# A change to a kernel

A Trainium2 kernel in raw Bass. Each change is traced through the code before it is run; then its result is given, and at the end why.

## The inputs

From the reference program:

~~~python
kernel_name = 'mk_pixart_resid_d2_seqx_r4_0a0f34'
~~~

The reference program's inputs, by name, type and shape:

~~~text
x: float32 [8, 256, 256]
ctx_1024: float32 [8, 120, 256]
condB_tau: float32 [8]
fside_BxS2_0: float32 [8, 120]
L0_xcond_Wq: float32 [256, 256]
L0_xcond_bq: float32 [256]
L0_xcond_Wk: float32 [256, 256]
L0_xcond_bk: float32 [256]
L0_xcond_Wv: float32 [256, 256]
L0_xcond_bv: float32 [256]
L0_xcond_Wo: float32 [256, 256]
L0_xcond_bo: float32 [256]
L0_ffn_ln1_g: float32 [256]
L0_ffn_ln1_b: float32 [256]
L0_ffn_ln2_g: float32 [256]
L0_ffn_ln2_b: float32 [256]
L0_ffn_wq: float32 [256, 256]
L0_ffn_bq: float32 [256]
L0_ffn_wk: float32 [256, 256]
L0_ffn_bk: float32 [256]
L0_ffn_wv: float32 [256, 256]
L0_ffn_bv: float32 [256]
L0_ffn_wo: float32 [256, 256]
L0_ffn_bo: float32 [256]
L0_ffn_gate_w: float32 [256, 8]
L0_ffn_gate_b: float32 [8]
L0_ffn_w1: float32 [8, 256, 1024]
L0_ffn_b1: float32 [8, 1024]
L0_ffn_w2: float32 [8, 1024, 256]
L0_ffn_b2: float32 [8, 256]
L1_xcond_Wq: float32 [256, 256]
L1_xcond_bq: float32 [256]
L1_xcond_Wk: float32 [256, 256]
L1_xcond_bk: float32 [256]
L1_xcond_Wv: float32 [256, 256]
L1_xcond_bv: float32 [256]
L1_xcond_Wo: float32 [256, 256]
L1_xcond_bo: float32 [256]
L1_ffn_Wc: float32 [256, 32, 4]
L1_ffn_bc: float32 [32, 4]
L1_ffn_W1: float32 [32, 4, 256, 32]
L1_ffn_b1: float32 [32, 4, 32]
L1_ffn_W2: float32 [32, 4, 256, 32]
L1_ffn_b2: float32 [32, 4, 256]
~~~

## The kernel

This version passes the check below. Parts that the changes do not touch are left out, as marked.

~~~python
from contextlib import ExitStack
import concourse.bass as bass
from concourse import mybir
from concourse.alu_op_type import AluOpType as ALU
F32 = mybir.dt.float32
BF = mybir.dt.bfloat16
I32 = mybir.dt.int32
U32 = mybir.dt.uint32
ACT = mybir.ActivationFunctionType
AX = mybir.AxisListType
NT = 16
NB = 8
CK = 120
CK2 = 2 * CK
CAP = 2048
NTILE = 23
EPS = 1e-5
QP = (0, 0, 0, 1, 1, 2)
KP = (0, 1, 2, 0, 1, 0)
T_KEYS = ((-3.01, -2.92, -2.8), (), (-3.03, -2.92, -2.8))
T_VALUES = -1.2
T_CROSS = (-3.7, -3.4, -2.95, -2.75, -2.5, -2.25)
T_SELF = (-3.95, -3.63, -3.61, -3.13, -2.78, -2.58, -2.33, -2.15)
EARLY = ((0, 0.213, 0.9), (0, 0.213, 0.9), (0, 0.35, 0.95))
T_MAX = ((-1.75, -0.312), (-1.57, -0.55), (-1.75, -0.312))
T_PROJECT = ((1.44, 1.57, 1.82, 2.56), (1.28, 1.36, 1.49, 1.66), (1.4, 1.5, 1.65, 2.03))
# ... lines 27 to 33 stand in the diff
T_WEIGHTS = (13.3, 13.5, 14.1, 14.3, 15.1, 15.3, 16.05)
V_BQ, V_BK = (0, 4, 8), (2, 6, 10)
V_G1, V_B1, V_G2, V_B2 = 12, 14, 16, 18
V_TAU, V_BC, V_BM1, V_BF1, V_GB = 20, 28, 29, 61, 125
C_DESC, C_K128, C_J, C_TIE, C_TRI, C_BASE, C_E, C_P, C_TOK = 0, 8, 24, 47, 79, 143, 151, 159, 160
def layer(n):
    return n // NB
def cross(n):
    return layer(n) != 1
def units(n):
    return 4 if cross(n) else 8
def place(n, u):
    hg = u if cross(n) else u // 2
    js = range(4) if cross(n) else (2 * (u % 2), 2 * (u % 2) + 1)
    return [(hg // 2, hg % 2, j) for j in js]
def pipeline(first, count, others):
# ... lines 50 to 52 left out
    def task(times, *segments):
        tasks.append([times, list(segments), 0])
    for n in range(first, first + count):
# ... lines 56 to 59 left out
        if cross(n):
# ... lines 61 to 63 left out
            task(at(T_CROSS), [("na", n, 0)], [("nb", n, 0)], [("zt", n)], [("qp", n)], [("qs", n)], [("qd", n), ("of", n)])
        else:
            task(at(T_SELF), [("na", n, 0)], [("nb", n, 1)], [("nb", n, 0)], [("zt", n)], [("qp", n)],
# ... lines 67 to 69 left out
        for qt in range(2):
            for u in range(per):
                segments.append(([("mh", n, 0)] if qt and u == 0 else []) + [("mx", n, qt * per + u)])
        segments += [[("mh", n, 1)], [("mt", n)]]
        task(at(even(2 * per + 3, *T_MAX[L])), *segments)
        task(at(T_PROJECT[L]), [("p0", n)], [("ps", n)], [("p1", n)], [("p2", n)])
        if L == 1:
            task(at(T_AFTER), [("xy", n), ("na", n, 2)], [("nb", n, 2), ("hs", n)], [("gt", n)], [("gl", n)], [("gr", n)],
                 [("gs", n)])
        if L == 2:
            task(at(T_FRONT), [("na", n, 3)], [("nb", n, 3)], [("ft", n)], [("fw", n)], [("fm", n)], [("fp", n)])
    for times, segments in others:
        task(times, *segments)
    tasks.sort(key=lambda t: t[0][0])
    out = []
    def sides(now):
        for t in tasks:
            times, segments, done = t
            while done < len(segments) and now >= times[min(done, len(times) - 1)]:
                out.extend(segments[done])
                done += 1
            t[2] = done
    for k in range(-60, 0):
        sides(k / 10)
    for n in range(first, first + count):
        m, U = n - first, units(n)
        for h in range(2 * U):
            if h % 2 == 0:
                out.append(("sc", n, h // 2))
            elif cross(n) and h > 1 or h % 4 == 1 and h > 1:
                out.append(("pv", n, h // 2 - 1))
            elif h == 1 and m and not cross(n - 1):
                out.append(("pv", n - 1, units(n - 1) - 1))
            sides(m + (h + 1) / (2 * U))
        if cross(n) or n + 1 == first + count:
            out.append(("pv", n, U - 1))
    for k in range(48):
        sides(count + k / 8)
    for t in tasks:
# ... lines 109 to 114 stand in the diff
        (T_LOADS, [[("ld", i)] for i in range(6)]),
        ((NB + 2.5,), [[("w3",)]]),
        (T_WEIGHTS, [[("ew", k)] for k in range(7)])])
    out += [("cnt",), ("fe", 0), ("fe", 1), ("fe", 2), ("ro", 0), ("fi", 0), ("ro", 1), ("own",)]
    for j in range(NTILE):
        out.append(("be", j))
        if j + 2 < NTILE:
            out.append(("ro", j + 2))
        if j + 1 < NTILE:
            out.append(("fi", j + 1))
        out.append(("se", j))
        if j in EARLY_KEYS:
            n = EARLY_KEYS[j]
            out += [("kp", n), ("ks", n), ("kr", n), ("kd", n)]
    out += [("a2",), ("tb", 2)]
    others = [([(0, 0.2, 0.9, b)[min(b, 3)] + t for t in (T_BEFORE[0], T_SUM.get(b, T_BEFORE[1]))], [[("bg", b)], [("ba", b)]])
# ... lines 131 to 141 stand in the diff
    for t in range(NT):
        if t + 1 < NT:
            out += [("tu", 2 * t + 2), ("tu", 2 * t + 3)]
        out.append(("cm", t))
    return out
STEPS = order()
def ordinals():
    no = {}
    for what, *key in STEPS:
        of = no.setdefault(what, {})
        of[tuple(key)] = len(of) + 1
    return no
# ... lines 154 to 159 stand in the diff
        users = list(users)
        for k, (step, left) in enumerate(users):
            self.of[step] = k % size
            self.free[step] = users[k - size][1] if k >= size else None
def bank_users():
    for what, *key in STEPS:
        s = (what, *key)
        if what in ("zt", "mx", "mt", "p1", "p2", "gt", "vp"):
            yield s, ({"zt": "z_turned", "mx": "max_done", "mt": "max_turned", "p1": "o_scaled", "p2": "resid",
                       "gt": "g_turned", "vp": "v_done"}[what], NO[what][tuple(key)])
        elif what in ("qp", "kp"):
            yield s, ("split_f", SPLIT[s] + 1)
        elif what == "gl":
            yield s, ("gate", 7 * (key[0] - 8) + 1)
        elif what == "gr":
            yield s, ("rank", 5 * (key[0] - 8) + 2)
        elif what == "ft":
            yield s, ("f_turned", 2 * (key[0] - 16) + 1)
        elif what == "fw":
            yield s, ("perm0", key[0] - 15)
        elif what == "fp":
            yield s, ("perm_turned", key[0] - 15)
        elif what == "cnt":
            yield s, ("rows_of", 1)
        elif what == "ro":
            yield s, ("zt_done", NO["ro"][tuple(key)])
        elif what == "e1":
            yield s, ("up", key[0] + 1)
        elif what == "e2":
            yield s, ("down", 8 * key[0] + key[1] + 1)
        elif what == "tu":
            yield s, ("turned_b" if key[0] % 2 else "turned_a", key[0] // 2 + 1)
SPLIT = {s: k for k, s in enumerate(s for s in STEPS if s[0] in ("qp", "kp"))}
UNIT = {s[1:]: k for k, s in enumerate(s for s in STEPS if s[0] == "sc")}
BANKS = Ring(3, bank_users())
def score_users():
    for what, *key in STEPS:
        s = (what, *key)
        if what == "sc":
            yield s, (("exp", UNIT[tuple(key)] + 1),)
# ... lines 200 to 206 stand in the diff
NORM = {s[1:]: k for k, s in enumerate(s for s in STEPS if s[0] == "na")}
NORMS = list(NORM)
HT = Ring(2, [(s, ("logits", s[1] - 7) if s[0] == "gt" else ("choice", s[1] - 15)) for s in STEPS if s[0] in ("gt", "ft")])
class Gate:
    def __init__(self, engine, sems):
        self.engine, self.sems, self.passed = engine, sems, {}
    def wait_ge(self, name, value):
        if self.passed.get(name, 0) < value:
            self.engine.wait_ge(self.sems[name], value)
            self.passed[name] = value
    def free(self, signal):
        if signal is not None:
            self.wait_ge(*signal)
# ... lines 220 to 222 left out
def key_slot(n):
    if cross(n):
        return n % NB // 2 % (4 if n < 16 else 3)
    return n % 4
def key_uses():
    sent, rows, before, last = {}, {}, {}, {}
    ns, nr = [0] * 4, [0] * 4
    for what, *key in STEPS:
        if what == "kd":
            n, k = key[0], key_slot(key[0])
# ... lines 233 to 235 left out
            before[n] = last.get((n < 16, k))
            last[n < 16, k] = n + 1 if cross(n) else n
    return sent, rows, before
KEY_SENT, KEY_ROWS, KEY_BEFORE = key_uses()
LOW = {(s[0][0] + "p", s[1]): k for k, s in enumerate(s for s in STEPS if s[0] in ("qs", "ks"))}
NB_AT = {s[1:]: k + 1 for k, s in enumerate(s for s in STEPS if s[0] == "nb")}
def twofold(n, i):
    return i == 0 and not cross(n)
def stats_done(k):
    return sum(6 if twofold(*s) else 5 for s in NORMS[:k])
# ... lines 246 to 248 left out
Z_STEPS = [s[1] for s in STEPS if s[0] == "zt"]
def build(nc, D, out, stack):
# ... lines 251 to 266 left out
    class Area:
        def __init__(self, start, end=nc.sbuf_usable_end):
            self.p, self.end = start, end
        def new(self, name, shape, dt=F32):
            t = at(name, shape, dt, self.p)
            self.p += size(shape, dt)
            assert self.p <= self.end, (name, self.p, self.end)
# ... lines 274 to 276 left out
    def over(ap, n, d):
        return ap.unsqueeze(d).broadcast_to([*ap.shape[:d], n, *ap.shape[d:]])
# ... lines 279 to 308 left out
    ctx = Area(r_end - 8192, r_end).new("ctx", [128, 2, NB * CK])
    kept_at = r_at - 2048
    kept = Area(kept_at, r_at)
    dsx, tb = kept.new("dsx", [3, NB * CK], BF), kept.ring("tb", 2, [128, 2, 8])
    class Attention:
        def __init__(self, tag):
            s, m = Area(s_at, kept_at), Area(r_at, r_end)
            self.ctx, self.dsx, self.tb = ctx, dsx, tb["ab".index(tag)]
# ... lines 317 to 336 left out
            if tag == "b":
                last = Area(far.p - 16 * CK2 * 2 - 8192, far.p - 8192)
                self.tke, self.rke = last.ring("tke", 2, [128, 2, CK2])
                self.spe = last.new("spe", [128, 3, 2 * CK2], BF)
# ... lines 341 to 347 left out
            assert m.p <= (r_end - 8192 if tag == "a" else r_at + 73728)
# ... lines 349 to 389 left out
    G = Area(r_at).new("G", [128, 2, 128, 64])
# ... lines 391 to 394 left out
    pT = fz.new("pT", [128, NT, 128], BF)
# ... lines 396 to 398 left out
    c2 = ta.new("c2", [128, 2, 128])
    Tmp = ta.ring("etmp", 4, [128, 8, 64])
    R = Area(r_at).new("R", [128, 2, 64, 128])
    Yn = Area(s_at).ring("Yn", 4, [128, 2, 256])
    names = ("idb va delta tb na nb split_m v_done max_done mh recip o_scaled resid gate rank cnt rows_of own mid_b "
             "ysum back fz perm sorted_b up down turned_b added "
             "z_turned split_f max_turned exp u_copied g_turned zt_done mid_a f_turned perm0 perm_turned sorted_a "
             "relu turned_a mhalf ohb0 rs split_r split_l offset xy y0 fr fl bd0 "
             "z_t proj v_t mx mt sc pv p1 p2 gt logits gr table ztr up_mm down_mm ft choice pt gp e1 e2 turn comb "
# ... lines 408 to 411 left out
    names += ["d_o0", "d_o1", "d_l0", "d_l1"] + [f"d_{w}_{t}" for w in ("ones", "sel") for t in "ab"]
    names += ["d_ones_c", "d_delta", "d_ctx", "d_dsx"]
    sems = {name: stack.enter_context(nc.semaphore(f"s_{name}")) for name in names}
    def vcol(i):
        return vec[:, i:i + 1]
    def bank(*step):
        return MB[BANKS.of[step]]
    def pair(*step):
        return PS[PAIRS.of[step]]
# ... lines 421 to 448 left out
    def ended(n):
        return "pv", UNIT[n, units(n) - 1] + 1
# ... lines 451 to 453 left out
    def norm_io(n, i):
        b = n % NB
        xs = [x[:, t, :] for t in (2 * b, 2 * b + 1)]
        ys = [y[:, t, :] for t in (2 * b, 2 * b + 1)]
        if i == 0:
            ready = ((f"d_x{b}", 16), ("resid", NO["p2"].get((n - 8,), 0)), ("back", b + 1))[layer(n)]
        else:
            ready = ("resid", NO["p2"].get((n,), 0))
        if (i == 0 and cross(n)) or i == 1:
            z = att(n).z[z_of(n) % 2]
            dst = [z[:, k, :] for k in range(2)]
        elif i == 3:
            dst = [Yz[b % 2][:, k, :] for k in range(2)]
        else:
            dst = ys
        return (ys if i == 2 else xs), dst, ready
    def normed(n):
        return "nb", NB_AT[n, 0 if cross(n) else 1]
    def tensor(e):
        g = Gate(e, sems)
        def z_turn(n):
            z, b = att(n).z[z_of(n) % 2], bank("zt", n)
# ... lines 476 to 478 left out
            for tt in range(2):
                for k in range(2):
                    i = e.transpose(b[:, 256 * k + 128 * tt:256 * k + 128 * tt + 128], z[:, tt, 128 * k:128 * k + 128], idf[:, :])
            i.then_inc(sems["z_t"], 1)
        def project_in(what, n):
            A, W, b = att(n), LW[layer(n)], bank(what, n)
            w = W.q if what == "qp" else W.k
            if what == "kp" and cross(n):
                rhs, cols = A.ctx[:, :, CK * (n % NB):CK * (n % NB) + CK2], CK2
# ... lines 488 to 498 left out
        def values_in(n):
            A, W, b = att(n), LW[layer(n)], bank("vp", n)
            if cross(n):
                lhs, m = [A.ctx[:, :, CK * (n % NB):CK * (n % NB) + CK]], CK
# ... lines 503 to 512 left out
        def maxima(n, u):
            A, b = att(n), bank("mx", n, u)
# ... lines 515 to 528 left out
        def max_turn(n):
            A, b = att(n), bank("mt", n)
# ... lines 531 to 536 left out
        def scores(n, u):
            A, ps = att(n), pair("sc", n, u)
# ... lines 539 to 543 left out
            for m, (half, gg, j) in enumerate(place(n, u)):
                for kt in range(tiles):
                    c, h = 256 * (tiles * m + kt), 2 * (4 * gg + j) + half
                    i = e.matmul(ps[0:keys, c:c + 256], K[0:101, h, keys * kt:keys * kt + keys], Q[0:101, h, :],
                                 start=True, stop=True)
            i.then_inc(sems["sc"], 1)
        def values(n, u):
# ... lines 551 to 559 left out
            for kt in range(tiles):
                for k, (p, m, (half, gg, j)) in enumerate(heads):
# ... lines 562 to 564 left out
                    if kt == tiles - 1 and k >= 4 - tiles:
                        i.then_inc(sems["pv"], 1)
        def sums_out(n):
            A, b = att(n), bank("p1", n)
            g.wait_ge(f"d_sel_{tag(n)}", 16)
            g.wait_ge("recip", 5 * count("p0", n))
            g.free(BANKS.free["p1", n])
            for k in range(4):
                i = e.matmul(b[:, 128 * k:128 * k + 128], A.sel[:, k, :], A.Lp[n % 2][:, :], start=True, stop=True)
            i.then_inc(sems["p1"], 1)
        def project_out(n):
            o, W, b = att(n).O[n % 2], LW[layer(n)], bank("p2", n)
            g.wait_ge("o_scaled", count("p1", n))
            g.free(BANKS.free["p2", n])
            for tt in range(2):
                for half in range(2):
                    i = e.matmul(b[:, 256 * tt:256 * tt + 256], o[:, half, 128 * tt:128 * tt + 128], W.o[:, half, :],
                                 start=half == 0, stop=half == 1)
            i.then_inc(sems["p2"], 1)
        def gate_turn(n):
            b = bank("gt", n)
            g.wait_ge("nb", NB_AT[n, 2])
            g.free(BANKS.free["gt", n])
            for tt in range(2):
                for k in range(2):
                    i = e.transpose(b[:, 256 * k + 128 * tt:256 * k + 128 * tt + 128],
                                    y[:, 2 * (n % NB) + tt, 128 * k:128 * k + 128], idf[:, :])
            i.then_inc(sems["gt"], 1)
        def gate_logits(n):
            b, h = bank("gl", n), hT[HT.of["gt", n]]
# ... lines 595 to 597 left out
            for tt in range(2):
                for k in range(2):
                    i = e.matmul(b[:, 8 * tt:8 * tt + 8], h[:, k, 128 * tt:128 * tt + 128], gw[:, k, :], start=k == 0, stop=k == 1)
            i.then_inc(sems["logits"], 1)
        def gate_rank(n):
            b, o = bank("gr", n), ohb[n % 2]
# ... lines 604 to 608 left out
            for tt in range(2):
                i = e.matmul(b[:, 8 * tt + 8:24], lo[:, 1, :], over(o[:, tt, :], 2 - tt, 1), start=False, stop=tt == 1)
            i.then_inc(sems["gr"], 1)
        def table():
            b = bank("cnt")
# ... lines 614 to 616 left out
        def tile_in(j):
            b = bank("ro", j)
# ... lines 619 to 624 left out
        def tile_up(j):
            ps, zz, w = pair("fi", j), mzT[j % 2], w1[j % 3]
# ... lines 627 to 632 left out
            for h in range(2):
                for f in range(4 * h, 4 * h + 4):
                    for k in range(2):
                        i = e.matmul(ps[:, 128 * f:128 * f + 128], w[:, k, 128 * f:128 * f + 128], zz[:, k, :],
# ... lines 637 to 647 left out
        def front_turn(n):
            b, zz = bank("ft", n), Yz[n % 2]
            g.wait_ge("nb", NB_AT[n, 3])
            g.free(BANKS.free["ft", n])
            for tt in range(2):
                for k in range(2):
                    i = e.transpose(b[:, 256 * k + 128 * tt:256 * k + 128 * tt + 128], zz[:, tt, 128 * k:128 * k + 128], idf[:, :])
            i.then_inc(sems["ft"], 1)
        def front_choice(n):
            b, h = bank("fw", n), hT[HT.of["ft", n]]
            g.wait_ge("d_wc", 16)
            g.wait_ge("f_turned", 2 * (n - 16) + 1)
            g.free(BANKS.free["fw", n])
            for k in range(2):
                i = e.matmul(b[:, 0:256], wc[:, k, :], h[:, k, :], start=k == 0, stop=k == 1)
            i.then_inc(sems["choice"], 1)
        def perm_turn(n):
            b, p = bank("fp", n), n - 16
            g.wait_ge("perm", 3 * (p + 1))
            g.free(BANKS.free["fp", n])
            for tt in range(2):
                i = e.transpose(b[:, 128 * tt:128 * tt + 128], perm[:, 8 * p + 4 * tt:8 * p + 4 * tt + 4, :], idf[:, :])
            i.then_inc(sems["pt"], 1)
        def sort(b, k):
            ps, done = pair("gp", b, k), 4 * (count("gp", b, k) - 1)
            g.wait_ge("perm_turned", b + 1)
            g.wait_ge("f_turned", 2 * (b + 1))
            g.wait_ge("fz", b + 1)
# ... lines 676 to 697 stand in the diff
                    s = 4 * (8 * b + q) + j
                    for k in range(2):
                        i = e.matmul(m[32 * j:32 * j + 32, 64 * q:64 * q + 64], v1[:, k, s, :], G[:, k, s, :],
                                     start=k == 0, stop=k == 1)
            i.then_inc(sems["e1"], 1)
        def sets_down(b, q):
            m, bd = bank("e2", b, q), BD[b % 2]
            g.wait_ge(f"d_v2{(0, 1, 2, 0)[b]}", 32 if b in (0, 3) else 16)
            g.wait_ge("relu", b + 1)
            g.free(BANKS.free["e2", b, q])
            for k in range(2):
                i = e.matmul(m[:, 256 * k:256 * k + 256], v2[:, 8 * b + q, 128 * k:128 * k + 128], bd[:, q, :, :],
                             start=True, stop=True)
            i.then_inc(sems["e2"], 1)
        def turn(m):
            b = bank("tu", m)
            g.wait_ge("down", 32)
            g.free(BANKS.free["tu", m])
            for n in range(2):
                for k in range(2):
                    i = e.transpose(b[:, 256 * n + 128 * k:256 * n + 128 * k + 128], R[:, k, 2 * m + n, :], idf[:, :])
            i.then_inc(sems["turn"], 1)
        def combine(t):
            ps = pair("cm", t)
# ... lines 722 to 725 left out
            for j in range(4):
                m, n = 2 * t + j // 2, j % 2
                i = e.matmul(ps[32 * j:32 * j + 32, 0:256], perm[:, 2 * m + n, :], Yn[m % 4][:, n, :], start=True, stop=True)
            i.then_inc(sems["comb"], 1)
        does = {"zt": z_turn, "qp": lambda n: project_in("qp", n), "kp": lambda n: project_in("kp", n), "vp": values_in,
                "mx": maxima, "mt": max_turn, "sc": scores, "pv": values, "p1": sums_out, "p2": project_out,
                "gt": gate_turn, "gl": gate_logits, "gr": gate_rank, "cnt": table, "ro": tile_in, "fi": tile_up,
                "se": tile_down, "ft": front_turn, "fw": front_choice, "fp": perm_turn, "gp": sort,
                "e1": sets_up, "e2": sets_down, "tu": turn, "cm": combine}
        for what, *key in STEPS:
            if what in does:
                does[what](*key)
    def scalar(e):
        g = Gate(e, sems)
        def turned(b, dst, step, scale=None, bias=None):
            if scale is None:
                return e.activation(dst[:, :, :], b[:, :].rearrange("p (k n) -> p k n", k=2), ACT.Identity)
            g.wait_ge("d_vec", 16)
            for k in range(2):
                i = e.activation(dst[:, k, :], b[:, 256 * k:256 * k + 256], ACT.Identity, bias=vcol(bias + k),
                                 scale=vcol(scale + k))
            return i
        def z_turn(n):
# ... lines 749 to 757 left out
            turned(bank("zt", n), att(n).zT[k % 2], n, *norm).then_inc(sems["z_turned"], 1)
        def project_in(what, n):
            A, b, k, L = att(n), bank(what, n), SPLIT[what, n], layer(n)
# ... lines 761 to 772 left out
            for dst in (hi, f32):
                if dst is f32:
                    g.wait_ge("split_r", k - 1)
                    g.wait_ge("delta", 4)
                for half in range(2):
                    src = b[:, 256 * half:256 * half + cols]
                    if what == "qp" and cross(n):
                        i = e.activation(dst[:, half, :], src, ACT.Identity, bias=A.tb[:, half, n % NB:n % NB + 1],
                                         scale=vcol(V_TAU + n % NB))
                    else:
                        i = e.activation(dst[:, half, :], src, ACT.Identity,
                                         bias=vcol((V_BQ if what == "qp" else V_BK)[L] + half))
            i.then_inc(sems["split_f"], 1)
        def max_turn(n):
# ... lines 787 to 789 left out
            e.activation(att(n).mT[n % 2][:, :], bank("mt", n)[0:32, 0:256], ACT.Identity).then_inc(sems["max_turned"], 1)
        def scores(n, u):
            unit = UNIT[n, u]
            keys, p, ps = CK if cross(n) else 128, att(n).P[unit % 3], pair("sc", n, u)
            g.wait_ge("sc", unit + 1)
            g.wait_ge("pv", unit - 2)
            e.activation(p[0:keys, :], ps[0:keys, :], ACT.Exp, scale=0.25).then_inc(sems["exp"], 1)
        def values(n, u):
            half, gg, j = place(n, u)[-1]
            if (gg, j) == (1, 3):
                g.wait_ge("pv", UNIT[n, u] + 1)
# ... lines 801 to 803 left out
                e.activation(att(n).Ub[n % 2][:, :, half, :], U[:, :].rearrange("p (g q) -> p g q", g=2),
                             ACT.Identity).then_inc(sems["u_copied"], 1)
        def gate_turn(n):
            g.wait_ge("gt", n - 7)
            g.free(HT.free["gt", n])
            turned(bank("gt", n), hT[HT.of["gt", n]], n, V_G2, V_B2).then_inc(sems["g_turned"], 1)
        def tile_in(j):
            b = bank("ro", j)
            g.wait_ge("ztr", j + 1)
            g.wait_ge("up_mm", 2 * (j - 1))
            for k in range(2):
                i = e.activation(mzT[j % 2][:, k, :], b[:, 128 * k:128 * k + 128], ACT.Identity, bias=vcol(V_B2 + k),
                                 scale=vcol(V_G2 + k))
            i.then_inc(sems["zt_done"], 1)
        def tile_turn(j):
# ... lines 819 to 822 left out
            for f in range(4):
                i = e.activation(mdT[j % 2][:, f, :], pair("fi", j)[:, 128 * f:128 * f + 128], ACT.Relu,
                                 bias=vec[:, bass.ds(v * 8 + (V_BF1 + f), 1)])
            i.then_inc(sems["mid_a"], 1)
        def front_turn(n):
            b = n - 16
            g.wait_ge("ft", b + 1)
            g.free(HT.free["ft", n])
            turned(bank("ft", n), hT[HT.of["ft", n]], n).then_inc(sems["f_turned"], 1)
            e.activation(z01[:, two(b), 0, :], Yz[n % 2][:, :, :], ACT.Identity).then_inc(sems["f_turned"], 1)
        def front_choice(n):
            b = n - 16
            g.wait_ge("choice", b + 1)
            e.activation(perm[:, 8 * b:8 * b + 8, :], bank("fw", n)[:, 0:256].rearrange("p (n t) -> p n t", t=32),
                         ACT.Identity, bias=vcol(V_BC)).then_inc(sems["perm0"], 1)
        def perm_turn(n):
            g.wait_ge("pt", n - 15)
# ... lines 840 to 851 stand in the diff
            g.wait_ge("up", b + 1)
            for j in range(4):
                i = e.activation(BD[b % 2][32 * j:32 * j + 32, :, j, :], Tmp[b][32 * j:32 * j + 32, :, :], ACT.Relu)
            i.then_inc(sems["relu"], 1)
        def turn(m):
            if m % 2 == 0:
                g.wait_ge("p2", 24)
                g.wait_ge("comb", m // 2 - 1)
                g.wait_ge("turn", m + 1)
                e.activation(Yn[m % 4][:, :, :], bank("tu", m)[:, :].rearrange("p (n d) -> p n d", n=2),
                             ACT.Identity).then_inc(sems["turned_a"], 1)
        does = {"zt": z_turn, "qp": lambda n: project_in("qp", n), "kp": lambda n: project_in("kp", n), "mt": max_turn,
                "sc": scores, "pv": values, "gt": gate_turn, "ro": tile_in, "be": tile_turn,
                "ft": front_turn, "fw": front_choice, "fp": perm_turn, "gc": sort, "e1": sets_up, "tu": turn}
        for what, *key in STEPS:
            if what in does:
                does[what](*key)
    def vector(e):
# ... lines 870 to 895 left out
        def norm_stats(n, i):
            k = NORM[n, i]
            r = k % 3
            src, _, ready = norm_io(n, i)
            done = stats_done(k)
            g.wait_ge(*ready)
            if k >= 3:
                g.wait_ge("nb", applied(k - 3))
            for t in range(2):
                e.bn_stats(st[r][:, t, :], src[t]).then_inc(sems["na"], 1)
            for t in range(2):
                g.wait_ge("na", done + 1 + t)
                e.bn_aggr(mv[r][:, t, :], st[r][:, t, :]).then_inc(sems["na"], 1)
            g.wait_ge("na", done + 4)
            e.tensor_scalar(ve[r][:, 0:2], mv[r][:, 0:2, 1], EPS, None, ALU.add).then_inc(sems["na"], 1)
            if twofold(n, i):
                e.tensor_scalar(ve[r][:, 2:4], mv[r][:, 0:2, 1], 1.0 + EPS, EPS * EPS, ALU.mult, ALU.add
                                ).then_inc(sems["na"], 1)
        def norm_apply(n, i):
            k = NORM[n, 0 if i == 1 else i]
            r = k % 3
            src, dst, _ = norm_io(n, i)
# ... lines 918 to 926 left out
            for t in range(2):
                w = 2 + t if i == 1 else t
                o = e.tensor_scalar(dst[t], src[t], mv[r][:, t, 0:1], rs[r][:, w:w + 1], ALU.subtract, ALU.mult)
            o.then_inc(sems["nb"], 1)
# ... lines 931 to 935 left out
        def values_in(n):
            A, W, b = att(n), LW[layer(n)], bank("vp", n)
# ... lines 938 to 942 left out
            for kt in range(tiles):
                i = e.tensor_tensor(A.Va[n % 4][0:m, kt, :, 0:32:2],
                                    b[0:m, 256 * kt:256 * kt + 256].rearrange("p (h r) -> p h r", r=16),
                                    W.bv[0:m, :].rearrange("p (h r) -> p h r", r=16), ALU.add)
            i.then_inc(sems["v_done"], 1)
        def maxima(n, u):
            A, b = att(n), bank("mx", n, u)
# ... lines 950 to 969 left out
        def sums_split(n):
            l, parts, k = att(n).Lr[n % 2], att(n).Lp[n % 2], 5 * (count("p0", n) - 1)
            g.wait_ge("recip", k + 1)
            g.wait_ge("p1", count("p1", n) - 2)
# ... lines 974 to 980 left out
        def sums_out(n):
            o = att(n).O[n % 2]
            g.wait_ge(f"d_o{n % 2}", 16 * (n // 2 + 1))
            g.wait_ge("p1", count("p1", n))
            e.tensor_tensor(o[:, :, :], o[:, :, :], bank("p1", n)[:, :].rearrange("p (h q) -> p h q", h=2),
                            ALU.mult).then_inc(sems["o_scaled"], 1)
        def project_out(n):
            res = (x if cross(n) else y)[:, two(n % NB), :]
            g.wait_ge("offset", count("of", n))
            g.wait_ge("p2", count("p2", n))
            e.tensor_tensor(res, res, bank("p2", n)[:, :].rearrange("p (t d) -> p t d", t=2),
                            ALU.add).then_inc(sems["resid"], 1)
        def gate_logits(n):
# ... lines 994 to 997 left out
            e.tensor_tensor(lg, bank("gl", n)[:, 0:16].rearrange("p (t e) -> p t e", e=8),
                            over(vec[:, V_GB:V_GB + 8], 2, 1), ALU.add).then_inc(sems["gate"], 1)
# ... lines 1000 to 1002 left out
            e.tensor_tensor(lg, lg, over(mx[:, :], 8, 2), ALU.is_equal).then_inc(sems["gate"], 1)
            g.wait_ge("gate", k + 3)
            e.tensor_tensor(lg, lg, over(cst[:, C_DESC:C_DESC + 8], 2, 1), ALU.mult).then_inc(sems["gate"], 1)
# ... lines 1006 to 1008 left out
            e.tensor_tensor(lg, lg, over(mx[:, :], 8, 2), ALU.is_equal).then_inc(sems["gate"], 1)
# ... lines 1010 to 1013 left out
        def gate_rank(n):
            b, lg, k = n - 8, oh[:, two(n - 8), :], 5 * (n - 8)
            old = carry[(b - 1) % 2][:, :] if b else cst[:, C_BASE:C_BASE + 8]
            m = bank("gr", n)
            g.wait_ge("gr", b + 1)
            g.wait_ge("rank", k)
            e.tensor_tensor(rk[:, :, :], m[:, 0:16].rearrange("p (t e) -> p t e", e=8), over(old, 2, 1),
                            ALU.add).then_inc(sems["rank"], 1)
            e.tensor_tensor(carry[b % 2][:, :], m[:, 16:24], old, ALU.add).then_inc(sems["rank"], 1)
# ... lines 1023 to 1025 left out
            e.tensor_reduce(posf[:, two(b)], rk[:, :, :], AX.X, ALU.add).then_inc(sems["rank"], 1)
            g.wait_ge("rank", k + 4)
            e.tensor_copy(pos[:, two(b)], posf[:, two(b)]).then_inc(sems["rank"], 1)
        def table():
            p = cst[:, C_P:C_P + 1]
            g.wait_ge("p2", 16)
# ... lines 1032 to 1035 left out
            e.tensor_tensor(cmp_[:, :, :], over(cnt[:, :], 16, 2), over(cst[:, C_K128:C_K128 + 16], 8, 1),
                            ALU.is_gt).then_inc(sems["cnt"], 1)
            g.wait_ge("cnt", 2)
            e.tensor_reduce(nt[:, :], cmp_[:, :, :], AX.X, ALU.add).then_inc(sems["cnt"], 1)
            g.wait_ge("cnt", 3)
            e.tensor_tensor(tri[:, :, :], over(nt[:, :], 8, 1), cst[:, C_TRI:C_TRI + 64].rearrange("p (a b) -> p a b", a=8),
                            ALU.mult).then_inc(sems["cnt"], 1)
            g.wait_ge("cnt", 4)
            e.tensor_reduce(binc[:, :], tri[:, :, :], AX.X, ALU.add).then_inc(sems["cnt"], 1)
            g.wait_ge("cnt", 5)
            e.tensor_tensor(bex[:, :], binc[:, :], nt[:, :], ALU.subtract).then_inc(sems["cnt"], 1)
            e.tensor_tensor(tej[:, :, :], over(binc[:, :], NTILE, 1), over(cst[:, C_J:C_J + NTILE], 8, 2),
                            ALU.is_le).then_inc(sems["cnt"], 1)
            g.wait_ge("cnt", 7)
            e.tensor_reduce(tef[:, :], tej[:, :, :], AX.X, ALU.add).then_inc(sems["cnt"], 1)
# ... lines 1051 to 1056 left out
            e.tensor_reduce(col[:, 0:1], ep[:, :], AX.X, ALU.add).then_inc(sems["cnt"], 1)
# ... lines 1058 to 1064 left out
            e.tensor_reduce(col[:, 1:2], ep[:, :], AX.X, ALU.add).then_inc(sems["cnt"], 1)
            e.tensor_scalar(col[:, 2:3], col[:, 0:1], CAP / 128, p, ALU.mult, ALU.add).then_inc(sems["cnt"], 1)
# ... lines 1067 to 1073 left out
            e.tensor_copy(rows_of[:, :], bank("cnt")[:, 0:NTILE]).then_inc(sems["rows_of"], 1)
        def own_rows():
# ... lines 1076 to 1079 left out
            e.tensor_tensor(rka[:, :, :], oh[:, :, :], over(offs[:, :], NT, 1), ALU.mult).then_inc(sems["own"], 1)
            g.wait_ge("own", 3)
            e.tensor_reduce(own[:, :], rka[:, :, :], AX.X, ALU.add).then_inc(sems["own"], 1)
            g.wait_ge("own", 4)
            e.tensor_tensor(posf[:, :], posf[:, :], own[:, :], ALU.add).then_inc(sems["own"], 1)
# ... lines 1085 to 1088 left out
        def tile_turn(j):
# ... lines 1090 to 1093 left out
            for f in range(4, 8):
                i = e.tensor_scalar(mdT[j % 2][:, f, :], pair("fi", j)[:, 128 * f:128 * f + 128],
                                    vec[:, bass.ds(expert[j] * 8 + (V_BF1 + f), 1)], 0.0, ALU.add, ALU.max)
            i.then_inc(sems["mid_b"], 1)
        def tile_down(j):
# ... lines 1099 to 1101 left out
            e.tensor_tensor(yt[j % 3][:, :], U[:, 0:256], b2[:, bass.ds(expert[j], 1), :], ALU.add).then_inc(sems["ysum"], 1)
        def back(b):
            g.wait_ge(f"d_g{b}", 32)
            for n in (2 * b, 2 * b + 1):
                i = e.tensor_tensor(x[:, n, :], x[:, n, :], y[:, n, :], ALU.add)
            i.then_inc(sems["back"], 1)
        def front_choice(n):
            b = n - 16
            g.wait_ge("fr", b + 1)
            e.tensor_copy(z01[:, two(b), 1, :], Yz[n % 2][:, :, :]).then_inc(sems["fz"], 1)
        def front_max(n):
            b = n - 16
            pc = perm[:, 8 * b:8 * b + 8, :]
            g.wait_ge("perm0", b + 1)
            e.tensor_tensor(pc, pc, over(cst[:, C_TIE:C_TIE + 32], 8, 1), ALU.add).then_inc(sems["perm"], 1)
            g.wait_ge("perm", 3 * b + 1)
            e.tensor_reduce(gmx[:, :], pc, AX.X, ALU.max).then_inc(sems["perm"], 1)
# ... lines 1119 to 1130 stand in the diff
            g.wait_ge("e1", b + 1)
            e.tensor_tensor(Tmp[b][:, :, :], bank("e1", b)[:, :].rearrange("p (q n) -> p q n", q=8),
                            over(vec[:, V_BM1 + 8 * b:V_BM1 + 8 * b + 8], 64, 2), ALU.add).then_inc(sems["up"], 1)
        def sets_down(b, q):
            s = 4 * (8 * b + q)
# ... lines 1136 to 1143 stand in the diff
                g.wait_ge("turn", m + 1)
                e.tensor_copy(Yn[m % 4][:, :, :], bank("tu", m)[:, :].rearrange("p (n d) -> p n d", n=2)
                              ).then_inc(sems["turned_b"], 1)
        def combine(t):
            g.wait_ge("comb", t + 1)
            e.tensor_tensor(x[:, t, :], x[:, t, :], pair("cm", t)[:, 0:256], ALU.add).then_inc(sems["added"], 1)
        does = {"in": copy_in, "a0": ones_and_delta, "a2": second_attention, "tb": query_bias,
                "na": norm_stats, "nb": norm_apply, "qs": lambda n: split_mid("qp", n), "ks": lambda n: split_mid("kp", n),
                "vp": values_in, "mx": maxima, "mh": max_split, "p0": sums_inverse, "ps": sums_split, "p1": sums_out, "p2": project_out,
                "gl": gate_logits, "gr": gate_rank, "cnt": table, "own": own_rows, "be": tile_turn,
                "se": tile_down, "ba": back, "fw": front_choice, "fm": front_max, "gc": sort, "e1": sets_up,
                "e2": sets_down, "tu": turn, "cm": combine}
        for what, *key in STEPS:
            if what in does:
                does[what](*key)
    def gpsimd(e):
# ... lines 1160 to 1167 left out
        def norm_stats(n, i):
# ... lines 1169 to 1171 left out
            if k >= 3:
                g.wait_ge("nb", applied(k - 3))
            g.wait_ge("na", stats_done(k + 1))
# ... lines 1175 to 1190 left out
        def offset(n):
            res = (x if cross(n) else y)[:, two(n % NB), :]
            g.wait_ge(f"d_W{layer(n)}", 16)
            g.wait_ge("nb", max(NB_AT[n, 0], normed(n)[1]))
            e.tensor_tensor(res, res, over(LW[layer(n)].bo, 2, 1), ALU.add).then_inc(sems["offset"], 1)
        def add_y(n):
            b = n - 8
            g.wait_ge("resid", count("p2", n))
            e.tensor_tensor(x[:, two(b), :], x[:, two(b), :], y[:, two(b), :], ALU.add).then_inc(sems["xy"], 1)
# ... lines 1200 to 1221 left out
            g.wait_ge("own", 6)
            for i in range(3):
                g.wait_ge(f"d_y{i}", 16 * len(range(i, NTILE, 3)))
            for n in (2 * b, 2 * b + 1):
                e.indirect_dma_start(y[:, n, :], None, yb, slots(n)).then_inc(sems[f"d_g{b}"], 16)
        def front_turn(n):
            b = n - 16
            zz = Yz[n % 2]
            g.wait_ge("ft", b + 1)
            g.wait_ge("f_turned", 2 * (b + 1))
            e.tensor_tensor(zz[:, :, :], zz[:, :, :], z01[:, two(b), 0, :], ALU.subtract).then_inc(sems["fr"], 1)
        def front_choice(n):
            b = n - 16
# ... lines 1235 to 1242 stand in the diff
                "kp": lambda n: split_rest("kp", n), "qs": lambda n: split_low("qp", n), "ks": lambda n: split_low("kp", n),
                "of": offset, "xy": add_y, "gs": scatter, "cnt": table, "fe": fetch, "ro": tile_in, "bg": gather_back,
                "ft": front_turn, "fw": front_choice, "ex": clear}
        for what, *key in STEPS:
            if what in does:
                does[what](*key)
    def sync(e):
        g = Gate(e, sems)
        def load_x(i):
            e.dma_start(x[:, two(i), :], xv[:, two(i), :]).then_inc(sems[f"d_x{i}"], 16)
        def load_weights(L):
            e.dma_start(LW[L].all[:, :], D[f"W{L}"]).then_inc(sems[f"d_W{L}"], 16)
        def first_loads(_):
# ... lines 1256 to 1303 left out
        def send(what, n):
# ... lines 1305 to 1307 left out
            if what == "q":
                dst, products, done, before = att(n).Qs[n % 4], QP, sems[f"d_q{n % 4}"], n - 4 if n >= 4 else None
            else:
                dst = (att(n).Kx if cross(n) else att(n).Ks)[key_slot(n)]
                products, done, before = KP, sems[f"d_k{key_slot(n)}"], KEY_BEFORE[n]
# ... lines 1313 to 1315 left out
            for i, p in enumerate(products):
                e.dma_start(dst[16 * i:16 * i + 16, :, 0:cols], b3[p]).then_inc(done, 16)
        def key_rows(n):
# ... lines 1319 to 1322 left out
            if cross(n):
                g.wait_ge("d_dsx", 48)
                dst, src = att(n).Kx[key_slot(n)], over(att(n).dsx[:, CK * (n % NB):CK * (n % NB) + CK2], 16, 1)
            else:
                dst, src = att(n).Ks[key_slot(n)], ones[3:6, 0:4096].rearrange("p (h n) -> p h n", h=16)
            e.dma_start(dst[96:99, :, :], src).then_inc(sems[f"d_r{key_slot(n)}"], 16)
# ... lines 1329 to 1333 left out
        def values(n, u):
            A = att(n)
            half, gg, j = place(n, u)[-1]
            if (half, gg, j) == (1, 1, 3):
                ub = A.Ub[n % 2]
                g.wait_ge("p2", n - 1)
# ... lines 1340 to 1344 left out
        def third_weights():
            g.wait_ge("p2", 8)
# ... lines 1347 to 1349 left out
        def rows_out(n):
            g.wait_ge("nb", NB_AT[n, 2])
# ... lines 1352 to 1370 left out
        def table():
            tile_weights(0)
            g.wait_ge("d_i", 16)
            tile_weights(1)
            g.wait_ge("p2", 16)
            g.wait_ge("offset", 16)
            e.dma_start(b2[:, :, :], D["b2"]).then_inc(sems["d_b2"], 16)
            tile_weights(2)
            first_rows()
        def tile_down(j):
            g.wait_ge("ysum", j + 1)
            e.dma_start(yb[128 * j:128 * j + 128, :], yt[j % 3][:, :]).then_inc(sems[f"d_y{j % 3}"], 16)
        def tile_up(j):
            if j + 2 < NTILE and j > 0:
                tile_weights(j + 2)
        def choice_weights():
# ... lines 1387 to 1392 stand in the diff
        def last_weights():
            g.wait_ge("p2", 24)
# ... lines 1395 to 1402 stand in the diff
            if t % 2:
                g.wait_ge("added", t + 1)
                e.dma_start(ov[:, t - 1:t + 1, :], x[:, t - 1:t + 1, :]).then_inc(sems["d_out"], 16)
        does = {"in": first_loads, "a0": first_attention, "a2": second_attention, "sl": selection, "ld": loads, "qd": lambda n: send("q", n),
                "kd": lambda n: send("k", n), "kr": key_rows, "mt": max_rows, "pv": values, "w3": third_weights,
                "hs": rows_out, "ew": expert_weights, "cnt": table, "fi": tile_up, "se": tile_down, "wc": choice_weights,
                "wt": set_weights, "ex": last_weights, "cm": combine}
        for what, *key in STEPS:
            if what in does:
                does[what](*key)
        g.wait_ge("d_out", 128)
    with nc.Block() as block:
        block.tensor(tensor)
        block.scalar(scalar)
# ... lines 1417 to 1422 left out
def _layouts(i):
# ... lines 1424 to 1444 left out
    for n in ("L0_xcond", "L0_ffn", "L1_xcond"):
        if n == "L0_ffn":
            sets.append((i[n + "_wq"], i[n + "_wk"], i[n + "_wv"], i[n + "_wo"],
                         i[n + "_bq"], i[n + "_bk"], i[n + "_bv"], i[n + "_bo"]))
        else:
            sets.append((i[n + "_Wq"].T, i[n + "_Wk"].T, i[n + "_Wv"].T, i[n + "_Wo"].T,
# ... lines 1451 to 1476 left out
    A["c2"] = np.ascontiguousarray(i["L1_ffn_b2"].reshape(128, 2, 128).transpose(2, 1, 0))
# ... lines 1478 to 1501 left out
~~~

## The check

Each version is built for the chip and then run in the instruction-level simulator with its race detector on. The run must end, and the outputs must be finite and agree with the reference within bounds. A version can fail by a data race, a semaphore race, a deadlock, NaN or inf, wrong values, a read of memory that it has not written, or a refusal by the build. The simulator fills memory that was never written with NaN and refuses most reads of bytes that still belong to an earlier tile.

## Change 1, to the kernel above

~~~diff
--- before.py
+++ after.py
@@ -27,7 +27,6 @@
 EARLY_KEYS = {4: 16, 9: 18}
 T_AFTER = (1.75, 2.0, 2.2, 2.35, 2.6, 2.7)
 T_FRONT = (2.1, 2.35, 2.6, 2.85, 3.1, 3.35)
-T_GATHER = (-0.0149, 0.25)
 T_BEFORE = (-4.8, -3.95)
 T_SUM = {1: -3.57, 2: -3.8}
 T_LOADS = (-3.2, -1.5, -0.5, 0.5, 1.0, 1.6)
@@ -109,6 +108,23 @@
         for s in t[1][t[2]:]:
             out.extend(s)
     return out
+def last_order():
+    def gp(b, k):
+        return ("gp", b, k)
+    def gc(b, k, c):
+        return ("gc", b, k, c)
+    out = [("p2", 22), gp(0, 0), gc(0, 0, 0), gc(0, 0, 1), ("fm", 21), gp(0, 1), gc(0, 1, 0), gc(0, 1, 1), ("wt",),
+           ("na", 22, 3), ("fp", 21), ("p0", 23), ("ps", 23), ("nb", 22, 3), gp(1, 0), gc(1, 0, 0), gp(1, 1), ("p1", 23),
+           ("ft", 22), gc(1, 0, 1), gc(1, 1, 0), ("p2", 23), gc(1, 1, 1), gp(2, 0), gc(2, 0, 0), ("na", 23, 3), gc(2, 0, 1),
+           gp(2, 1), gc(2, 1, 0), ("fw", 22), ("nb", 23, 3), gc(2, 1, 1), gp(3, 0), gc(3, 0, 0), ("ft", 23), ("fm", 22),
+           gc(3, 0, 1), ("fw", 23), gp(3, 1), gc(3, 1, 0), ("fp", 22), gc(3, 1, 1), ("fm", 23), gp(4, 0), gc(4, 0, 0),
+           gc(4, 0, 1), ("fp", 23), gp(4, 1), gc(4, 1, 0), gc(4, 1, 1)]
+    for b in range(5, NB):
+        for k in range(2):
+            out += [gp(b, k), gc(b, k, 0), gc(b, k, 1)]
+    return out
+def copy_on(b, k, c):
+    return "a" if c == 0 or (k == 0 and b % 2 == 0) else "b"
 def order():
     out = [("in", 0), ("a0",), ("tb", 0)]
     out += pipeline(0, 16, [
@@ -131,11 +147,11 @@
               for b in range(NB)]
     others.append(([NB + 0.05], [[("wt",)]]))
     others.append(([-0.2, 0.6], [[("sl",)], [("wc",)]]))
-    for b in range(NB):
-        t = max(NB + T_GATHER[0] + T_GATHER[1] * b, b + T_FRONT[-1] + 0.1)
-        others.append(([t, t + T_GATHER[1] / 2], [[("gp", b, 0), ("gc", b, 0, 0), ("gc", b, 0, 1)],
-                                                  [("gp", b, 1), ("gc", b, 1, 0), ("gc", b, 1, 1)]]))
-    out += pipeline(16, 8, others)
+    steps = pipeline(16, 8, others)
+    end = steps.index(("pv", 23, 3)) + 1
+    last = last_order()
+    assert sorted(steps[end:]) == sorted(s for s in last if s[0] not in ("gp", "gc"))
+    out += steps[:end] + last
     out += [("ex",)] + [("e1", b) for b in range(4)]
     out += [("e2", b, q) for b in range(4) for q in range(8)]
     out += [("tu", 0), ("tu", 1)]
@@ -154,6 +170,8 @@
 NO = ordinals()
 def count(what, *key):
     return NO[what][key]
+def copies(engine, b, k):
+    return sum(copy_on(*s[1:]) == engine for s in STEPS if s[0] == "gc" and s[1:3] <= (b, k))
 class Ring:
     def __init__(self, size, users):
         self.of, self.free = {}, {}
@@ -200,7 +218,7 @@
         elif what == "fi":
             yield s, (("mid_a", key[0] + 1), ("mid_b", key[0] + 1))
         elif what == "gp":
-            yield s, (("sorted_a" if key[1] == 0 else "sorted_b", 2 * key[0] + 2),)
+            yield s, tuple((f"sorted_{w}", copies(w, key[0], key[1])) for w in "ab")
         elif what == "cm":
             yield s, (("added", key[0] + 1),)
 PAIRS = Ring(2, score_users())
@@ -676,22 +694,24 @@
             g.wait_ge("fl", b + 1)
             for signal in PAIRS.free["gp", b, k] or ():
                 g.free(signal)
-            for r in range(4):
-                if r >= 2:
-                    g.wait_ge("gp", done + r - 1)
+            for pair_of in ((0, 2), (1, 3)):
+                if pair_of[0]:
+                    g.wait_ge("gp", done + 2)
                 for tt in range(2):
                     t = 2 * b + tt
                     for part in range(3):
                         z = z2[:, t, :] if part == 2 else z01[:, t, part, :]
-                        i = e.matmul(ps[:, 512 * (r % 2) + 256 * (r // 2) + 128 * tt:][:, 0:128],
-                                     z[32 * r:32 * r + 32, 128 * k:128 * k + 128], pT[32 * r:32 * r + 32, t, :],
-                                     start=part == 0, stop=part == 2)
-                i.then_inc(sems["gp"], 1)
+                        for r in pair_of:
+                            i = e.matmul(ps[:, 512 * (r // 2) + 256 * (r % 2) + 128 * tt:][:, 0:128],
+                                         z[32 * r:32 * r + 32, 128 * k:128 * k + 128], pT[32 * r:32 * r + 32, t, :],
+                                         start=part == 0, stop=part == 2)
+                            if (tt, part) == (1, 2):
+                                i.then_inc(sems["gp"], 1)
         def sets_up(b):
             m = bank("e1", b)
             g.wait_ge("d_v1", 16)
-            g.wait_ge("sorted_a", 16)
-            g.wait_ge("sorted_b", 16)
+            g.wait_ge("sorted_a", copies("a", 7, 1))
+            g.wait_ge("sorted_b", copies("b", 7, 1))
             g.free(BANKS.free["e1", b])
             for q in range(8):
                 for j in range(4):
@@ -840,12 +860,12 @@
             e.activation(pT[:, two(n - 16), :], bank("fp", n)[:, 0:256].rearrange("p (t s) -> p t s", t=2),
                          ACT.Identity).then_inc(sems["perm_turned"], 1)
         def sort(b, k, c):
-            if k == 0:
+            if copy_on(b, k, c) == "a":
                 g.wait_ge("gp", 4 * count("gp", b, k))
                 g.wait_ge("pv", len(UNIT))
-                dst = G[:, k, :, 8 * b:8 * b + 8].rearrange("p s (t a c) -> p c a t s", a=2, c=2)
-                src = pair("gp", b, k)[:, :].rearrange("p (c a t s) -> p c a t s", c=2, a=2, t=2)
-                e.activation(dst[:, c], src[:, c], ACT.Identity).then_inc(sems["sorted_a"], 1)
+                dst = G[:, k, :, 8 * b:8 * b + 8].rearrange("p s (t c a) -> p c s t a", c=2, a=2)[:, c]
+                src = pair("gp", b, k)[:, :].rearrange("p (c a t s) -> p c s t a", c=2, a=2, t=2)[:, c]
+                e.activation(dst, src, ACT.Identity).then_inc(sems["sorted_a"], 1)
         def sets_up(b):
             g.wait_ge("bd0", 2)
             g.wait_ge("e2", 8 * (b - 1))
@@ -1119,12 +1139,12 @@
             g.wait_ge("perm", 3 * b + 2)
             e.tensor_tensor(pc, pc, over(gmx[:, :], 32, 2), ALU.is_equal).then_inc(sems["perm"], 1)
         def sort(b, k, c):
-            if k == 1:
+            if copy_on(b, k, c) == "b":
                 g.wait_ge("gp", 4 * count("gp", b, k))
                 g.wait_ge("pv", len(UNIT))
-                dst = G[:, k, :, 8 * b:8 * b + 8].rearrange("p s (t a c) -> p c a t s", a=2, c=2)
-                src = pair("gp", b, k)[:, :].rearrange("p (c a t s) -> p c a t s", c=2, a=2, t=2)
-                e.tensor_copy(dst[:, c], src[:, c]).then_inc(sems["sorted_b"], 1)
+                dst = G[:, k, :, 8 * b:8 * b + 8].rearrange("p s (t c a) -> p c s t a", c=2, a=2)[:, c]
+                src = pair("gp", b, k)[:, :].rearrange("p (c a t s) -> p c s t a", c=2, a=2, t=2)[:, c]
+                e.tensor_copy(dst, src).then_inc(sems["sorted_b"], 1)
         def sets_up(b):
             g.wait_ge("p2", 24)
             g.wait_ge("offset", 24)
@@ -1136,8 +1156,8 @@
             g.wait_ge("d_c2", 16)
             g.wait_ge("e1", 4)
             g.wait_ge("e2", 8 * b + q + 1)
-            e.tensor_tensor(R[:, :, :, s:s + 4].rearrange("p k n s -> p k s n"), bank("e2", b, q)[:, :].rearrange("p (k s n) -> p k s n", k=2, s=4),
-                            over(c2[:, :, s:s + 4], 64, 3), ALU.add).then_inc(sems["down"], 1)
+            e.tensor_tensor(R[:, :, :, s:s + 4], bank("e2", b, q)[:, :].rearrange("p (k s n) -> p k n s", k=2, s=4),
+                            over(c2[:, :, s:s + 4], 64, 2), ALU.add).then_inc(sems["down"], 1)
         def turn(m):
             if m % 2:
                 g.wait_ge("comb", m // 2 - 1)
@@ -1235,8 +1255,8 @@
             g.wait_ge("fz", b + 1)
             e.tensor_tensor(z2[:, two(b), :], Yz[n % 2][:, :, :], z01[:, two(b), 1, :], ALU.subtract).then_inc(sems["fl"], 1)
         def clear():
-            g.wait_ge("sorted_a", 16)
-            g.wait_ge("sorted_b", 16)
+            g.wait_ge("sorted_a", copies("a", 7, 1))
+            g.wait_ge("sorted_b", copies("b", 7, 1))
             for b in BD:
                 e.memset(b[:, :, :, :], 0.0).then_inc(sems["bd0"], 1)
         does = {"in": constants, "ld": loads, "na": norm_stats, "qp": lambda n: split_rest("qp", n),
@@ -1387,6 +1407,7 @@
             e.dma_start(wc[:, :, :], D["wc"]).then_inc(sems["d_wc"], 16)
         def set_weights():
             g.wait_ge("pv", len(UNIT))
+            g.wait_ge("d_o1", 16 * 12)
             e.dma_start(v1[:, :, :, :], D["v1"]).then_inc(sems["d_v1"], 16)
             for q in (0, 24):
                 e.dma_start(v2[:, q:q + 8, :], D["v2"][:, q:q + 8, :]).then_inc(sems["d_v20"], 16)
@@ -1395,8 +1416,9 @@
             g.wait_ge("offset", 24)
             g.wait_ge("v_done", count("vp", 23))
             e.dma_start(c2[:, :, :], D["c2"]).then_inc(sems["d_c2"], 16)
-            g.wait_ge("sorted_a", 16)
-            g.wait_ge("sorted_b", 16)
+            g.wait_ge("sorted_a", copies("a", 7, 1))
+            g.wait_ge("sorted_b", copies("b", 7, 1))
+            g.wait_ge("e1", 4)
             for b in (1, 2):
                 e.dma_start(v2[:, 8 * b:8 * b + 8, :], D["v2"][:, 8 * b:8 * b + 8, :]).then_inc(sems[f"d_v2{b}"], 16)
         def combine(t):
~~~

### Trace

1. The diff in order.
 - `T_GATHER` goes. `last_order()` and `copy_on()` are new.
 - `order()` cuts the layer-2 pipeline after `("pv",23,3)` and appends a hand-written tail, guarded by an assert.
 - `copies()` is new. `score_users` frees a gp pair on both `sorted_a` and `sorted_b`.
 - Tensor `sort`: row tiles run as (0,2) then (1,3), with new PSUM columns.
 - `sets_up`, `clear` and `last_weights` wait for `copies(...)` in place of 16.
 - Scalar and vector `sort`: engine chosen by `copy_on`; new src and dst views.
 - Vector `sets_down`: the R view is iterated k, n, s.
 - Sync: `set_weights` also waits for `d_o1` 192, `last_weights` for `e1` 4.

2. Does the assert hold? `sides(8.0)` runs before `("pv",23,3)` is appended, so the remainder is every segment timed after 8.0, taking the unprinted `at` to add n-16. T_PROJECT[2] for n=22 gives 7.4, 7.5, 7.65, 8.03, leaving p2(22). For n=23 it gives 8.4, 8.5, 8.65, 9.03: p0, ps, p1, p2. T_FRONT for n=21 is 7.1 to 8.35, leaving fm at 8.1 and fp at 8.35. For 22 it starts at 8.1 and for 23 at 9.1, so all six steps of each remain. `wt` at 8.05 remains. `last_order` has p2 22; fm and fp 21; four p-steps of 23; six front steps of 22 and six of 23; wt. The multisets match, and the tuples sort without comparing mixed types.

3. Does a tail step depend on a later one? na(22,3) follows p2(22), and na(23,3) follows p2(23). nb(22), ft(22), fw(22), fm(22), fp(22) appear in that order, and so do those of 23. fw(23) precedes fp(22), but the `perm` increments come only from fm, in order 21, 22, 23, so `perm >= 3*(p+1)` keeps its meaning. gp(5) needs fp(21), fw(21) and ft(21); gp(6) and gp(7) need fp(22) and fp(23), both placed before the loop. ft(23) reuses the hT slot of ft(21), freed by fw(21). Each step waits only on earlier steps, so no cycle arises here.

4. Semaphore counts. `copy_on` sends c=0 to "a", and c=1 to "a" only for k=0 and even b. Engine a: 16+4 = 20; engine b: 12; total 32, the number of gc steps. gp(0,0) yields a=2, b=0; the wait for 0 is skipped by `Gate`. gp(0,1) yields a=3, b=1. (1,0) yields a=4, b=2; (7,1) yields 20 and 12. Does the prefix count match issue order? The tail lists gc(1,0,0), gp(1,1), gc(1,0,1), gc(1,1,0), gc(1,1,1): lexicographic on each engine, and so are the rest. gp(1,0) waits for `sorted_a` 2, gp(1,1) for a=3, b=1; both copies precede it in the list.

5. Row tiles and banks. The output is `512*(r//2)+256*(r%2)+128*tt`: r=0 goes to bank 0 at 0, r=2 to bank 1 at 512, r=1 to bank 0 at 256, r=3 to bank 1 at 768. The Trainium skill's PSUM page says two TensorE writes from different row tiles into one bank and quadrant collide. Tiles 0 and 2 are in different banks. Before (1,3) stands `g.wait_ge("gp", done + 2)`; r=0 and r=2 each increment at (tt,part)=(1,2), so both have completed. For gp(0,0) that value is 2; for the last, done=60, it is 62. Four increments per gp keep `4*count` right for the copies.

6. Could `start` clear a group that is still open? The same page says it clears bits over the whole bank. In bank 0, r=0 finishes parts 0 to 2 of tt=0 before its tt=1 start, and r=2 interleaves only in bank 1. r=1 starts after r=0 has ended; finished data stays. No partial sum is lost.

7. Layout of the copies. The new PSUM index is c*512+a*256+t*128+s with r=2c+a, as `(c a t s)` reads. The destination `(t c a)` gives 4t+2c+a = 4t+r, the same place as the old 4t+2a+c with r=2a+c. Both views are [128, 128, 2, 2], with three free dimensions each. Example: r=3, t=1 comes from 512+256+128 and lands in column 8b+7. Values agree.

8. Scalar and vector may now copy one pair at the same time. c=0 is bank 0, c=1 is bank 1, so they do not meet in a bank. The G elements are disjoint (4t+0,1 against 4t+2,3). Both wait for `gp` 4*count, so no matmul is still writing.

9. G lies at `r_at` over the attention buffers, and each engine now writes either k half. What orders older tenants? Every copy has `g.wait_ge("pv", len(UNIT))`, closing Q, K and P. Late n=22 attention data ends in tensor p2(22), now the first tail step, ahead of every gp and so of every copy. For n=23, the old order already ran both halves of gc(0) before p0(23), so a tenant there would have collided without regard to engine. The exact offsets are left out; nothing printed shows a new overlap.

10. `set_weights` waits for `d_o1` 192. Vector waits `16*(n//2+1)` at n=23, also 192. The load belongs to sync's `values` at (23,3), issued before `wt` on the same queue. Its printed gate is p2 >= 22, meaning p2(21), long past. No hang follows.

11. `last_weights` waits for `e1` 4 before the v2 blocks 1 and 2. Does e1 need those blocks? e1 waits for `d_v1`, issued at `wt`, the sorted counts and bank frees. e1(3) needs `up` 1, from vector `sets_up(0)`, which waits p2, offset and e1 1. None waits for `d_v21` or for `relu`, so the wait is met, and e2(1) gets its block afterwards.

12. `sets_down`: the source `(k s n) -> p k n s` is [128,2,64,4]; `over(c2[...],64,2)` gives [128,2,64,4] with c2 indexed by k and s; R[:, :, :, s:s+4] matches. The same sums land in the same elements. R overlays G, and `e1` 4 still stands before it.

13. The pair frees of `cm` for t=0 and t=1 now carry two signals. Its waiting lines are left out, but sc after fi already had a two-signal free, and all copies are complete by then through `sets_up`.

14. Weighing: counts, banks, layout and order all close. The riskiest new access is r=1 writing bank 0 after r=0, closed by `g.wait_ge("gp", done + 2)`. The residual doubt is the unseen SBUF layout under G. The forecast is that the version passes.

Verdict before the run: it passes the check (chance of passing: 87 in 100).

### Result

The version passed the check. It also gave the right result on a Trainium2 chip.

## Why change 1 passed

A near version failed with a data race:

~~~text
PsumBankConflict: PSUM bank conflict (core 0): DVE READ(PS0) and the earlier Activation READ(PS0) both use PSUM bank 0, partitions 0-31, and nothing orders them: the earlier instruction is Activation instruction #572 and engine DVE is only synchronized with Activation instructions through #568.
Prior Instruction I-8594 : ACT Activation wait:S[s_gp]>=8 out=[dt.float32@G_194_set+8192:[[16384, 128], [64, 128], [1, 4]]] in=[dt.float32@PS0_set:[[1024, 128], [1, 128], [256, 2], [512, 2]], 0, 1, 0] func=ActivationFunctionType.Identity  update:S[s_sorted_a]++1
[cut]
~~~

From that version to this one (the hunks that bear on the fault; one other is left out):

~~~diff
--- before.py
+++ after.py
@@ -124,6 +124,6 @@
             out += [gp(b, k), gc(b, k, 0), gc(b, k, 1)]
     return out
-def copy_on(b, k, t):
-    return "a" if t == 0 or (k == 0 and b % 2 == 0) else "b"
+def copy_on(b, k, c):
+    return "a" if c == 0 or (k == 0 and b % 2 == 0) else "b"
 def order():
     out = [("in", 0), ("a0",), ("tb", 0)]
@@ -695,5 +695,5 @@
             for signal in PAIRS.free["gp", b, k] or ():
                 g.free(signal)
-            for pair_of in ((0, 1), (2, 3)):
+            for pair_of in ((0, 2), (1, 3)):
                 if pair_of[0]:
                     g.wait_ge("gp", done + 2)
@@ -703,5 +703,5 @@
                         z = z2[:, t, :] if part == 2 else z01[:, t, part, :]
                         for r in pair_of:
-                            i = e.matmul(ps[:, 512 * (r % 2) + 256 * (r // 2) + 128 * tt:][:, 0:128],
+                            i = e.matmul(ps[:, 512 * (r // 2) + 256 * (r % 2) + 128 * tt:][:, 0:128],
                                          z[32 * r:32 * r + 32, 128 * k:128 * k + 128], pT[32 * r:32 * r + 32, t, :],
                                          start=part == 0, stop=part == 2)
@@ -860,10 +860,10 @@
             e.activation(pT[:, two(n - 16), :], bank("fp", n)[:, 0:256].rearrange("p (t s) -> p t s", t=2),
                          ACT.Identity).then_inc(sems["perm_turned"], 1)
-        def sort(b, k, t):
-            if copy_on(b, k, t) == "a":
+        def sort(b, k, c):
+            if copy_on(b, k, c) == "a":
                 g.wait_ge("gp", 4 * count("gp", b, k))
                 g.wait_ge("pv", len(UNIT))
-                dst = G[:, k, :, 8 * b + 4 * t:8 * b + 4 * t + 4].rearrange("p s (a c) -> p s a c", a=2)
-                src = pair("gp", b, k)[:, :].rearrange("p (c a t s) -> p t s a c", c=2, a=2, t=2)[:, t]
+                dst = G[:, k, :, 8 * b:8 * b + 8].rearrange("p s (t c a) -> p c s t a", c=2, a=2)[:, c]
+                src = pair("gp", b, k)[:, :].rearrange("p (c a t s) -> p c s t a", c=2, a=2, t=2)[:, c]
                 e.activation(dst, src, ACT.Identity).then_inc(sems["sorted_a"], 1)
         def sets_up(b):
@@ -1139,10 +1139,10 @@
             g.wait_ge("perm", 3 * b + 2)
             e.tensor_tensor(pc, pc, over(gmx[:, :], 32, 2), ALU.is_equal).then_inc(sems["perm"], 1)
-        def sort(b, k, t):
-            if copy_on(b, k, t) == "b":
+        def sort(b, k, c):
+            if copy_on(b, k, c) == "b":
                 g.wait_ge("gp", 4 * count("gp", b, k))
                 g.wait_ge("pv", len(UNIT))
-                dst = G[:, k, :, 8 * b + 4 * t:8 * b + 4 * t + 4].rearrange("p s (a c) -> p s a c", a=2)
-                src = pair("gp", b, k)[:, :].rearrange("p (c a t s) -> p t s a c", c=2, a=2, t=2)[:, t]
+                dst = G[:, k, :, 8 * b:8 * b + 8].rearrange("p s (t c a) -> p c s t a", c=2, a=2)[:, c]
+                src = pair("gp", b, k)[:, :].rearrange("p (c a t s) -> p c s t a", c=2, a=2, t=2)[:, c]
                 e.tensor_copy(dst, src).then_inc(sems["sorted_b"], 1)
         def sets_up(b):
~~~

The easiest place to break is the pair of copies that now run on two engines. `copy_on` sends c=0 to ScalarE and, for k=1 or odd b, c=1 to VectorE. Both wait for the same `gp` count and nothing orders them against each other. The view `"p (c a t s) -> p c s t a"` with `[:, c]` keeps c=0 in columns 0 to 511, bank 0, and c=1 in 512 to 1023, bank 1. The matmul column `512 * (r // 2) + 256 * (r % 2)` puts r = 2c+a there, so each copy still holds complete columns of `G`.

The near version split by t. Its source `[[1024, 128], [1, 128], [256, 2], [512, 2]]` steps 512, so one copy reads both banks. The named ScalarE instruction waits `s_gp` >= 8 and writes at offset 8192, which fits `gc(0, 1, 0)`; the VectorE partner is likely `gc(0, 1, 1)`. The message gives the rule: unordered reads by two engines conflict in one bank and partitions. The PSUM page agrees, reads against reads included.

With banks set by `r // 2`, the concurrent tiles had to change, here to `((0, 2), (1, 3))`. The old pairs (0, 1) and (2, 3) would each meet in one bank (not run).

The trace in hindsight. Step 8 decided it: c=0 and c=1 read different banks; steps 5 and 7 supply the layout. Recounted: 20 and 12 copies, `gp` thresholds 2 and 62, pair frees (2, 0), (3, 1), (4, 2), `d_o1` 192, column 896 to 8b+7. Step 14 ranked the matmul of r=1 highest; the near run shows the ScalarE and VectorE reads as another sharp place, which step 8 had closed. Step 2 took `at` as adding n-16, step 9 rested on left-out offsets under `G`, step 10 on the unprinted `d_o1` increment, and step 13 on unprinted waits in `combine`. The pass settles these for the simulator, and the correct chip result agrees.

To carry over. When the evacuation of one PSUM pair is split over ScalarE and VectorE, expand each source view into columns and check that no bank is shared by both engines. When banks are reassigned to make that true, recheck that concurrent row tiles still write different banks.
